# Reworked ending of the last batch: gated residual formed in two parts, with earlier result loads, separate load semaphores and a new release of the output-projection banks

A Trainium2 kernel in raw Bass, reviewed for correctness before it was run.

## The reference

~~~python
import numpy as np
import jax
import jax.numpy as jnp
def _softmax(x, axis=-1):
    return jax.nn.softmax(x, axis=axis)
def _gelu(x):
    return jax.nn.gelu(x, approximate=True)
def _silu(x):
    return jax.nn.silu(x)
def _sigmoid(x):
    return jax.nn.sigmoid(x)
def _layernorm(x, axis=-1, eps=1e-05):
    m = jnp.mean(x, axis=axis, keepdims=True)
    v = jnp.var(x, axis=axis, keepdims=True)
    return (x - m) / jnp.sqrt(v + eps)
def _scatter_add(tgt, idx, src, axis=0):
    return tgt.at[idx].add(src)
def _segment_sum(src, seg, n):
    return jax.ops.segment_sum(src, seg, n)
kernel_name = 'mk_recurrent_d1_jaxref_r4_df7796'
def setup_inputs(seed: int=0):
    np.random.seed(seed)
    _w = jnp.asarray
    def _L0_attn_setup():
        import jax, jax.numpy as jnp
        import numpy as np
        import math
        B, S, DM = (1, 512, 1024)
        H, HKV, HD = (32, 8, 128)
        EPS = 1e-06
        NEG_INF = -1e+30
        def _alibi_slopes(n_heads: int) -> np.ndarray:
            start = 2 ** (-2 ** (-(math.log2(n_heads) - 3)))
            return np.array([start * start ** i for i in range(n_heads)], dtype=np.float32)
        def _rmsnorm(t, w):
            tf = t.astype(jnp.float32)
            inv = jax.lax.rsqrt(jnp.mean(tf * tf, axis=-1, keepdims=True) + EPS)
            return (tf * inv * w).astype(t.dtype)
        key = jax.random.key(seed)
        ks = jax.random.split(key, 5)
        std = 0.02
        return {'x': jax.random.normal(ks[0], (B, S, DM), dtype=jnp.float32), 'Wq': jax.random.normal(ks[1], (H * HD, DM), dtype=jnp.float32) * std, 'Wk': jax.random.normal(ks[2], (HKV * HD, DM), dtype=jnp.float32) * std, 'Wv': jax.random.normal(ks[3], (HKV * HD, DM), dtype=jnp.float32) * std, 'Wo': jax.random.normal(ks[4], (H * HD, DM), dtype=jnp.float32).T * (std / math.sqrt(2 * 32)), 'q_norm_w': jnp.ones((HD,), dtype=jnp.float32), 'k_norm_w': jnp.ones((HD,), dtype=jnp.float32)}
    _L0_attn_in = _L0_attn_setup()
    def _L0_ffn_setup():
        import jax, jax.numpy as jnp
        import numpy as np
        B_, S, D_IN, D_OUT = (4, 512, 1024, 1024)
        N, RANK, ALPHA = (8, 16, 32)
        SCALE = ALPHA / RANK
        key = jax.random.key(seed)
        kx, ka, kb, kw, kbias = jax.random.split(key, 5)
        x = jax.random.normal(kx, (B_, S, D_IN), dtype=jnp.float32)
        lora_A = jax.random.normal(ka, (N, RANK, D_IN), dtype=jnp.float32) * (1.0 / np.sqrt(D_IN))
        lora_B = jax.random.normal(kb, (N, D_OUT, RANK), dtype=jnp.float32) * (1.0 / np.sqrt(RANK))
        W = jax.random.normal(kw, (D_OUT, D_IN), dtype=jnp.float32) * (1.0 / np.sqrt(D_IN))
        bias = jax.random.normal(kbias, (D_OUT,), dtype=jnp.float32) * 0.01
        lora_weights = jnp.full((N,), 1.0 / N, dtype=jnp.float32)
        return {'x': x, 'lora_A': lora_A, 'lora_B': lora_B, 'W': W, 'bias': bias, 'lora_weights': lora_weights}
    _L0_ffn_in = _L0_ffn_setup()
    _d = {'L0_attn_x': _L0_attn_in['x'], 'L0_attn_Wq': _L0_attn_in['Wq'], 'L0_attn_Wk': _L0_attn_in['Wk'], 'L0_attn_Wv': _L0_attn_in['Wv'], 'L0_attn_Wo': _L0_attn_in['Wo'], 'L0_attn_q_norm_w': _L0_attn_in['q_norm_w'], 'L0_attn_k_norm_w': _L0_attn_in['k_norm_w'], 'L0_ffn_lora_A': _L0_ffn_in['lora_A'], 'L0_ffn_lora_B': _L0_ffn_in['lora_B'], 'L0_ffn_W': _L0_ffn_in['W'], 'L0_ffn_bias': _L0_ffn_in['bias'], 'L0_ffn_lora_weights': _L0_ffn_in['lora_weights']}
    _x0 = _d['L0_attn_x']
    _d['L0_attn_x'] = jax.random.normal(jax.random.fold_in(jax.random.key(seed), 1), (4, 512, 1024), dtype=_x0.dtype)
    del _x0
    return _d
def reference(L0_attn_x, L0_attn_Wq, L0_attn_Wk, L0_attn_Wv, L0_attn_Wo, L0_attn_q_norm_w, L0_attn_k_norm_w, L0_ffn_lora_A, L0_ffn_lora_B, L0_ffn_W, L0_ffn_bias, L0_ffn_lora_weights):
    def _L0_attn_ref(x, Wq, Wk, Wv, Wo, q_norm_w, k_norm_w):
        import jax, jax.numpy as jnp
        import numpy as np
        import math
        B, S, DM = (1, 512, 1024)
        H, HKV, HD = (32, 8, 128)
        EPS = 1e-06
        NEG_INF = -1e+30
        def _alibi_slopes(n_heads: int) -> np.ndarray:
            start = 2 ** (-2 ** (-(math.log2(n_heads) - 3)))
            return np.array([start * start ** i for i in range(n_heads)], dtype=np.float32)
        def _rmsnorm(t, w):
            tf = t.astype(jnp.float32)
            inv = jax.lax.rsqrt(jnp.mean(tf * tf, axis=-1, keepdims=True) + EPS)
            return (tf * inv * w).astype(t.dtype)
        b, s, _ = x.shape
        G = H // HKV
        q = (x @ Wq.T).reshape(b, s, H, HD).transpose(0, 2, 1, 3)
        k = (x @ Wk.T).reshape(b, s, HKV, HD).transpose(0, 2, 1, 3)
        v = (x @ Wv.T).reshape(b, s, HKV, HD).transpose(0, 2, 1, 3)
        q = _rmsnorm(q, q_norm_w)
        k = _rmsnorm(k, k_norm_w)
        qg = q.reshape(b, HKV, G, s, HD)
        scores = jnp.einsum('bkgqd,bksd->bkgqs', qg, k) / math.sqrt(HD)
        slopes = jnp.asarray(_alibi_slopes(H)).reshape(HKV, G)
        pos = jnp.arange(s, dtype=jnp.float32)
        rel = pos[None, :] - pos[:, None]
        bias = jnp.where(rel > 0, NEG_INF, slopes[:, :, None, None] * rel)
        attn = jax.nn.softmax(scores + bias[None], axis=-1)
        out = jnp.einsum('bkgqs,bksd->bkgqd', attn, v)
        out = out.reshape(b, H, s, HD).transpose(0, 2, 1, 3).reshape(b, s, H * HD)
        return out @ Wo.T
    def _L0_ffn_ref(x, lora_A, lora_B, W, bias, lora_weights):
        import jax, jax.numpy as jnp
        import numpy as np
        B_, S, D_IN, D_OUT = (4, 512, 1024, 1024)
        N, RANK, ALPHA = (8, 16, 32)
        SCALE = ALPHA / RANK
        h = jnp.einsum('bsd,nrd->nbsr', x, lora_A)
        coef = (SCALE * lora_weights)[:, None, None]
        lora_out = jnp.einsum('nbsr,nor->bso', h, lora_B * coef)
        base = jnp.einsum('bsd,od->bso', x, W) + bias
        return base + lora_out
    x = L0_attn_x
    xn = _layernorm(x, axis=-1)
    s = _L0_attn_ref(xn, L0_attn_Wq, L0_attn_Wk, L0_attn_Wv, L0_attn_Wo, L0_attn_q_norm_w, L0_attn_k_norm_w)
    g = _silu(_L0_ffn_ref(xn, L0_ffn_lora_A, L0_ffn_lora_B, L0_ffn_W, L0_ffn_bias, L0_ffn_lora_weights))
    x = x + s * g
    return x
_drawn_inputs = setup_inputs
def setup_inputs(seed=0):
    import zlib
    import numpy as np
    out = dict(_drawn_inputs(seed))
    spreads = {'L0_attn_q_norm_w': (1.0, 0.6),
     'L0_attn_k_norm_w': (1.0, 0.6),
     'L0_ffn_lora_weights': (0.125, 0.6)}
    factors = {'L0_ffn_bias': 186.427}
    for name, (base, spread) in spreads.items():
        noise = np.random.default_rng([zlib.crc32(name.encode()), seed]).standard_normal(out[name].shape)
        drawn = base * np.exp(spread * noise) if base else spread * noise
        out[name] = jnp.asarray(drawn.astype(out[name].dtype))
    for name, factor in factors.items():
        out[name] = (out[name] * factor).astype(out[name].dtype)
    return out
~~~

## The kernel before

This version passed the check below.

Parts that the change does not touch are left out, as marked.

~~~python
from contextlib import ExitStack
import concourse.bass as bass
from concourse import mybir
ALU = mybir.AluOpType
ACT = mybir.ActivationFunctionType
F32 = mybir.dt.float32
F32R = mybir.dt.float32r
P = 128
BATCH, S, D = 4, 512, 1024
H, HKV, HD = 32, 8, 128
G = H // HKV
NT = S // P
NK = D // P
TILE = 1024
PW = P * NT * (NT + 1) // 2
RMS_EPS, LN_EPS = 1e-6, 1e-5
LORA_SCALE = 2.0
MASKED = -1e38
NG = BATCH * HKV
NH = NG * G
NV = NH
HALF = 448
COL = {"q0": 0, "q1": 128, "k": 256, "gate": 384, "q2": 512, "q3": 640, "v": 768}
NP = 7
HW = 2 * NP
P1, P2, P6, P7, P4, P5, P3 = range(NP)
UNIT = [(P1, P2), (P6, P7), (P4,), (P5, P3)]
FRESH = (P1, P6, P4, P5)
CHAINED = {P2: P1, P7: P6, P3: P5}
FILLS = [P1, P2, P7, P4, P6, P5, P3]
FILL_AT = {P1: (0, 0), P2: (0, 512), P7: (2, 0), P4: (2, 512), P6: (2, 0), P5: (0, 0), P3: (0, 512)}
FILL_SUM = {P7: 1, P6: 2, P5: 3, P3: 4}
KEPT = [P1, P2, P3, P5, P7, P4, P6]
DIRECT = 2 * P3
ON_DVE = 2 * P7
P_AT = [P * i * (i + 1) // 2 for i in range(NT)]
PT_AT = [sum(S - P * m for m in range(k)) for k in range(NT)]
# ... lines 38 to 68 left out
TURNS = turn_order()
TR = {key: i for i, key in enumerate(TURNS)}
LO = {key: i for i, key in enumerate(k for k in TURNS if k[0] != "z")}
PROJS = proj_order()
PJ = {key: i for i, key in enumerate(PROJS)}
# ... lines 74 to 79 left out
def build_layer(nc, x_tok, x_first, xT, wa, wo, wT, lora_a, lora_bt, lw, ffn_b, qw, kw, rel, slopes,
                ident, outT):
    with ExitStack() as ctx:
        def sb(name, shape, dt=F32):
            return ctx.enter_context(nc.sbuf_tensor(name, shape, dt))
        def ps(name):
            return ctx.enter_context(nc.psum_tensor(name, [P, 512], F32))
        def sem(name):
            return ctx.enter_context(nc.semaphore(name))
        weff = nc.dram_tensor("weff", [NK, P, TILE], F32).ap()
        wo_in = nc.dram_tensor("wo_in", [HKV * 4, P, TILE], F32).ap()
        wu = nc.dram_tensor("wu", [HKV * HW, P, 2 * HALF], F32).ap()
        gate_dram = nc.dram_tensor("gate_dram", [2 * NK, P, S], F32).ap()
        xtok = sb("xtok", [P, NT, D])
        xh, xl = sb("xh", [P, NP, 4, 256], F32R), sb("xl", [P, NP, 4, 256], F32R)
        acc = sb("acc", [P, NK, S])
        wh, wl = sb("wh", [P, 4, 2, HALF], F32R), sb("wl", [P, 4, 2, HALF], F32R)
        wb_hi, wb_lo = sb("wb_hi", [P, 2, TILE], F32R), sb("wb_lo", [P, 2, TILE], F32R)
# ... lines 98 to 117 left out
        mv = sb("mv", [P, NT, 2])
        proj_ps = [ps("proj0"), ps("proj1")]
        sc_ps = [ps("sc0"), ps("sc1")]
        tr_ps = [ps("tr0"), ps("tr1"), ps("tr2")]
        ot_ps = ps("ot")
        merge_ps = [sc_ps[0], sc_ps[1], ot_ps]
        ident_in, const_in, rel_in = sem("ident_in"), sem("const_in"), sem("rel_in")
        lw_in, x_in, fb_in = sem("lw_in"), sem("x_in"), sem("fb_in")
        wo_copied = sem("wo_copied")
        lora_in = [sem("lora_in0"), sem("lora_in1")]
        x0_in = [sem(f"x0_in{t}") for t in range(NT)]
        wt_in = [sem(f"wt_in{k}") for k in range(NK)]
        weff_out = [sem("weff_out0"), sem("weff_out1")]
        prep_in, prep_bst = [sem("prep_in0"), sem("prep_in1")], [sem("prep_bst0"), sem("prep_bst1")]
        prep_tst = [sem("prep_tst0"), sem("prep_tst1")]
        w_in = [sem(f"w_in{i}") for i in range(4)]
        b_in = [sem("b_in0"), sem("b_in1")]
        gate_out = sem("gate_out")
        fin_in = [sem(f"fin_in{i}") for i in range(4)]
        res_out = [sem(f"res_out{i}") for i in range(4)]
        u_done, w_half = sem("u_done"), sem("w_half")
        out_done, s_done, tr_done, pv_done, weff_done = (
            sem(n) for n in ("out_done", "s_done", "tr_done", "pv_done", "weff_done"))
        u_act, w_hi_done, wb_hi_done = sem("u_act"), sem("w_hi_done"), sem("wb_hi_done")
        exp_done, tr_hi, ot_hi, v_hi_done = (sem(n) for n in ("exp_done", "tr_hi", "ot_hi", "v_hi_done"))
        gate_cols = sem("gate_cols")
        sq_done, ln_done, r0_done = sem("sq_done"), sem("ln_done"), sem("r0_done")
        z_free, gate_exp, lora_hi = sem("z_free"), sem("gate_exp"), sem("lora_hi")
        ln_log, ln_r0 = sem("ln_log"), sem("ln_r0")
        w_ready, wb_ready, bias_ready, v_ready = (
            sem(n) for n in ("w_ready", "wb_ready", "bias_ready", "v_ready"))
        sum_ready, slope_ready, lora_ready, fin_done = (
            sem(n) for n in ("sum_ready", "slope_ready", "lora_ready", "fin_done"))
        u_dve, scored, rs_ready, prob_ready, tr_free, ot_free, out_free = (
            sem(n) for n in ("u_dve", "scored", "rs_ready", "prob_ready", "tr_free", "ot_free", "out_free"))
        w_first = sem("w_first")
        newton, k_ready, q_ready = sem("newton"), sem("k_ready"), sem("q_ready")
        gate_step, gate_ready = sem("gate_step"), sem("gate_ready")
        qkw_step, qkw_ready, lora_scaled, weff_ready = (
            sem(n) for n in ("qkw_step", "qkw_ready", "lora_scaled", "weff_ready"))
        ln_stat, ln_newton, ln_ready, ln_var = (
            sem(n) for n in ("ln_stat", "ln_newton", "ln_ready", "ln_var"))
        fin_step = sem("fin_step")
        prep_t = [sem("prep_t0"), sem("prep_t1")]
        passed = sem("passed")
        CONSTS = 3
        def flat(t, f32=False):
            ap = t[:]
            if len(ap.shape) == 3:
                ap = ap.rearrange("p a n -> p (a n)")
            elif len(ap.shape) == 4:
                ap = ap.rearrange("p a b n -> p (a b n)")
            return ap.bitcast(F32) if f32 else ap
        def prep_place(g, h):
            if (g, h) == (0, 1):
                return misc[:]
            return flat(acc if (g, h) in ((0, 0), (1, 0)) else xtok)
        def prep_tile(g, h, a, c):
            at = 2 * a + c
            return prep_place(g, h)[:, at * 896:at * 896 + 896].rearrange("p (k n) -> p k n", k=2)
        def wt_slot(half, k):
            if half == 1:
                return flat(xtok)[:, 512 * k:512 * k + 512]
            return flat(raw)[:, 512 * k:512 * k + 512] if k < 7 else flat(acc)[:, 3584:4096]
        lora_a_raw, lora_b_raw = misc[:, 0:TILE], misc[:, TILE:2 * TILE]
        lora_a_hi, lora_a_lo = flat(qT_hi), flat(qT_lo)
        lora_b_hi, lora_b_lo = wb_hi[:, 1, :], wb_lo[:, 1, :]
        def result_slots(b, c):
            if b + 1 == BATCH and c >= 4:
                if c == 7:
                    return e_buf[:], z_buf[:]
# ... lines 189 to 203 left out
        def _(sp):
            def load_w(w):
                if w >= HW * NG:
                    return
                n, at = divmod(w, HW)
# ... lines 209 to 271 left out
            def store_gate_rows(half):
                for k in range(NK):
                    sp.wait_ge(weff_ready, half * NK + k + 1)
                    sp.dma_start(weff.rearrange("c d (k o) -> d c k o", k=NK)[:, 4 * half:4 * half + 4, k, :],
                                 wt_slot(half, k).rearrange("p (c o) -> p c o", o=P)
                                 ).then_inc(weff_out[half], 16)
            def store_gate(n):
                b, g = divmod(n, HKV)
                sp.wait_ge(gate_ready, n + 1)
                sp.dma_start(gate_dram[b % 2 * NK + g], z_buf[:]).then_inc(gate_out, 16)
            def load_result(b, half):
                if half == 0 and b + 1 < BATCH:
                    sp.wait_ge(tr_done, TR["x", b + 1, 2 * NP - 1] + 1)
                sp.wait_ge(gate_out, 16 * (HKV * b + 4 * half + 4))
                for c in range(4 * half, 4 * half + 4):
                    x, gate = result_slots(b, c)
                    if b + 1 < BATCH or half == 0:
                        need(sp, res_out[c % 4], 16 * (2 * b + half))
                    sp.dma_start(x, xT[b * NK + c]).then_inc(fin_in[c % 4], 16)
                    sp.dma_start(gate, gate_dram[b % 2 * NK + c]).then_inc(fin_in[c % 4], 16)
            def store_result(b, half):
                for c in range(4 * half, 4 * half + 4):
                    sp.wait_ge(fin_done, b * NK + c + 1)
                    sp.dma_start(outT[b * NK + c], result_slots(b, c)[0]).then_inc(res_out[c % 4], 16)
            for t in range(NT):
                sp.dma_start(xtok[:, t, :], x_first[:, t, :]).then_inc(x0_in[t], 16)
            load_gate_rows(0)
            load_weights(0, 0)
            sp.wait_ge(lora_ready, 2)
            load_weights(0, 1)
            store_gate_rows(0)
            store_halves(0, 0)
            store_halves(0, 1)
            sp.wait_ge(tr_done, TR["x", 0, 2 * NP - 1] + 1)
            load_gate_rows(1)
# ... lines 307 to 336 left out
            def step(n, j):
# ... lines 338 to 342 left out
                if j == 0:
                    if g == 1 and ending is not None:
                        store_result(ending, 1)
                    if n + 1 < HKV:
                        store_sums(n + 1, 1)
                    load_product(n + 1, P6)
                    load_product(n + 1, P7)
                    if new is not None:
                        sp.wait_ge(prep_tst[1], 16 * new)
                        load_weights(new, 0)
# ... lines 353 to 355 left out
                if j == 1:
                    if new is not None:
                        store_halves(new, 0)
                    load_product(n + 1, P4)
                    if g == 0 and ending is not None:
                        store_result(ending, 0)
                    load_product(n + 1, P5)
                if j == 2:
                    if g == 0 and ending is not None:
                        load_result(ending, 1)
                    if new is not None:
                        store_sums(new, 0)
                    load_product(n + 1, P3)
                    if new is not None:
                        sp.wait_ge(prep_tst[0], 16 * (new + 1))
                        load_weights(new, 1)
                        load_gate_weights(new, 1)
                    if n + 1 == NG:
                        load_result(b, 0)
                if j == 3:
                    if new is not None:
                        store_halves(new, 1)
                    load_product(n + 2, P1)
                    load_product(n + 2, P2)
                    store_gate(n)
                    if g == 3 and 0 < b < BATCH - 1:
                        load_x(b + 1)
                    if g == 7 and b + 1 < BATCH:
                        load_result(b, 0)
            for n in range(NG):
                for j in range(G):
                    step(n, j)
            load_b(NV - 1)
            load_result(BATCH - 1, 1)
            store_result(BATCH - 1, 0)
            store_result(BATCH - 1, 1)
            for i in range(4):
                sp.wait_ge(res_out[i], 16 * 2 * BATCH)
            sp.wait_ge(gate_out, 16 * NG)
            for h in range(2):
                sp.wait_ge(weff_out[h], 16 * NK)
                sp.wait_ge(prep_bst[h], 32 * HKV)
                sp.wait_ge(prep_tst[h], 16 * HKV)
        @block.tensor
        def _(pe):
            def three(out, hi_l, lo_l, hi_r, lo_r, first, last, onto=False):
                pe.matmul(out, hi_l, hi_r, start=first, stop=False, skip_group_check=onto)
                pe.matmul(out, hi_l, lo_r, start=False, stop=False, skip_group_check=onto)
                return pe.matmul(out, lo_l, hi_r, start=False, stop=last, skip_group_check=onto)
            def proj_bank(key):
                at = PJ[key]
                if at >= 2:
                    old = PROJS[at - 2]
                    if old[0] == "o":
                        pe.wait_ge(out_free, 4 * old[1] + old[2] + 1)
                    elif old[2] == P1:
                        pe.wait_ge(u_act, u_act_count(old[1], P2, old[3]))
                    else:
                        ended = {P6: P7, P4: P4, P5: P3}[old[2]]
                        pe.wait_ge(u_dve, u_dve_count(old[1], ended, old[3]))
                return proj_ps[at % 2]
            def turn_bank(key):
                at = TR[key]
                if at >= 3:
                    old = TURNS[at - 3]
                    if old[0] == "z":
                        pe.wait_ge(z_free, old[1] + 1)
                    else:
                        pe.wait_ge(tr_free, LO[old] + 1)
                return tr_ps[at % 3]
            def piece(n, p, t):
                if p in FRESH:
                    bank = proj_bank(("u", n, p, t))
                else:
                    bank = proj_ps[PJ["u", n, CHAINED[p], t] % 2]
                    if p == P2:
                        pe.wait_ge(u_act, u_act_count(n, P1, t))
# ... lines 433 to 438 left out
                for h in range(2):
                    w = HW * n + 2 * p + h
                    if t == 0 and w < ON_DVE:
                        pe.wait_ge(w_first, w + 1)
                    elif t == 0:
                        pe.wait_ge(w_ready, w + 1 - ON_DVE)
                    for i in range(2):
                        k = 2 * h + i
                        mm = three(bank[:, 0:HALF], xh[:, p, k, tok], xl[:, p, k, tok],
                                   wh[:, w % 4, i, :], wl[:, w % 4, i, :],
                                   p in FRESH and k == 0, k == 3, p in CHAINED)
# ... lines 450 to 452 left out
            def turn_x(key):
# ... lines 454 to 456 left out
                if p in FILL_SUM:
                    pe.wait_ge(sum_ready, 4 * b + FILL_SUM[p])
                else:
                    pe.wait_ge(ln_ready, 4 * b + (4 if p == P4 else 2))
                bank = turn_bank(key)
                for i in range(2):
                    for t in range(2):
                        c = col + (2 * (f % 2) + i) * P
                        mm = pe.transpose(bank[:, i * 256 + t * P:i * 256 + t * P + P],
                                          xtok[:, row + t, c:c + P], ident_sb[:])
                mm.then_inc(tr_done, 1)
            def turn_rows(key, col):
                bank = turn_bank(key)
                for t in range(NT):
                    mm = pe.transpose(bank[:, t * P:t * P + P], raw[:, t, col:col + P], ident_sb[:])
# ... lines 472 to 511 left out
            def out_proj(v, c):
                bank = proj_bank(("o", v, c))
                pair = v % 4 // 2
                for hh in range(2):
                    w = slice(hh * 512 + c * P, hh * 512 + c * P + P)
                    mm = three(bank[:], wb_hi[:, v % 2, w], wb_lo[:, v % 2, w],
                               o_hi[:, pair, hh, :], o_lo[:, pair, hh, :], hh == 0, hh == 1)
                mm.then_inc(out_done, 1)
            def merge_gate(half, k):
                n = half * NK + k
# ... lines 522 to 526 left out
            for f in range(4):
                turn_x(("x", 0, f))
            pe.wait_ge(lora_ready, 2)
            for k in range(NK):
                merge_gate(0, k)
# ... lines 532 to 603 left out
        def _(act):
# ... lines 605 to 640 left out
            def take_piece(n, p, t):
                act.wait_ge(u_done, u_count(n, p, t))
                act.activation(raw[:, t + 2 if p == P1 else t, 0:HALF],
                               proj_ps[PJ["u", n, P1, t] % 2][:, 0:HALF], ACT.Copy).then_inc(u_act, 1)
            def squares(heads, row, turn):
                need(act, sq_done, turn - 1)
# ... lines 647 to 838 left out
        def _(pool):
# ... lines 840 to 861 left out
            def bias_of(m):
# ... lines 863 to 866 left out
                pool.tensor_scalar(bias_sb[:, m % 2, :], rel_sb[:], slope[:, m % H:m % H + 1], None,
                                   ALU.mult).then_inc(bias_ready, 1)
            def values_lo(n):
                pool.wait_ge(v_hi_done, n + 1)
                pool.tensor_tensor(v_lo[:], raw[:, :, COL["v"]:COL["v"] + HD], v_hi[:], ALU.subtract
                                   ).then_inc(v_ready, 1)
            def x_sum(b, what):
                r11, r12 = xtok[:, 0:2, 0:512], xtok[:, 0:2, 512:1024]
                r21, r22 = xtok[:, 2:4, 0:512], xtok[:, 2:4, 512:1024]
                if what == P7:
                    pool.wait_ge(ln_ready, 4 * b + 4)
                    pool.tensor_tensor(r21, r11, r21, ALU.subtract).then_inc(sum_ready, 1)
                if what == P6:
                    pool.wait_ge(sum_ready, 4 * b + 1)
                    pool.wait_ge(tr_done, TR["x", b, 5] + 1)
                    pool.tensor_tensor(r21, r22, r21, ALU.subtract).then_inc(sum_ready, 1)
                if what == P5:
                    pool.wait_ge(sum_ready, 4 * b + 2)
                    pool.wait_ge(tr_done, TR["x", b, 1] + 1)
                    pool.tensor_tensor(r11, r21, r11, ALU.add).then_inc(sum_ready, 1)
                if what == P3:
                    pool.wait_ge(tr_done, TR["x", b, 3] + 1)
                    pool.tensor_tensor(r12, r12, r21, ALU.subtract).then_inc(sum_ready, 1)
            def weight_sums(g, h):
                b11, b12, b21, b22 = (prep_tile(g, h, a, c) for a in range(2) for c in range(2))
# ... lines 892 to 899 left out
            pool.wait_ge(lora_hi, 1)
            pool.tensor_tensor(lora_a_lo, lora_a_raw, lora_a_hi, ALU.subtract).then_inc(lora_ready, 1)
            pool.wait_ge(lora_hi, 2)
            pool.tensor_tensor(lora_b_lo, lora_b_raw, lora_b_hi, ALU.subtract).then_inc(lora_ready, 1)
            pool.wait_ge(const_in, 16 * CONSTS)
            for i, (width, factor) in enumerate(((4, 2.0 ** -1), (8, 2.0 ** -2), (16, 2.0 ** -4))):
                need(pool, slope_ready, i)
                pool.tensor_scalar(slope[:, width:2 * width], slope[:, 0:width], factor, None, ALU.mult
                                   ).then_inc(slope_ready, 1)
            wait_alone(pool, slope_ready, 3)
            for p in (P7, P6, P5, P3):
                x_sum(0, p)
# ... lines 912 to 919 left out
            def step(n, j):
                b, g = divmod(n, HKV)
                m, v = 4 * n + j, 4 * n + j - 2
                next_x = b + 1 if b + 1 < BATCH else None
                bias_of(m + 1)
                low_b(v + 1)
                if (g, j) == (6, 3) and next_x is not None and b > 0:
                    x_sum(next_x, P7)
                if (g, j) == (7, 0) and next_x is not None:
                    x_sum(next_x, P6)
                if j == 0:
                    values_lo(n)
                if (g, j) == (7, 0) and next_x is not None:
                    x_sum(next_x, P5)
                if (g, j) == (7, 1) and next_x is not None:
                    x_sum(next_x, P3)
                if j in (1, 3) and n + 2 < HKV:
                    weight_sums(n + 2, j // 2)
                if g == 0 and b > 0 and j in (1, 3):
                    finish(b - 1, j // 2)
                low_product(*[(n + 1, P6), (n + 1, P4), (n + 1, P3), (n + 2, P1)][j])
                if (g, j) == (6, 3) and b == 0:
                    x_sum(1, P7)
                if j != 2:
                    low_product(*[(n + 1, P7), (n + 1, P5), None, (n + 2, P2)][j])
            def finish(b, half):
                for c in range(4 * half, 4 * half + 4):
                    x, gate = result_slots(b, c)
                    pool.wait_ge(fin_step, b * NK + c + 1)
                    pool.tensor_tensor(x, x, gate, ALU.add).then_inc(fin_done, 1)
            for n in range(NG):
                for j in range(G):
                    step(n, j)
            low_b(NV - 1)
            for half in range(2):
                finish(BATCH - 1, half)
        @block.vector
        def _(dve):
            def newton_step(b):
                r, t, x = rinv_x[:], tmp_x[:], var_x[:]
                dve.tensor_tensor(t, r, r, ALU.mult).then_inc(ln_newton, 1)
                dve.wait_ge(ln_newton, 5 * b + 1)
                dve.tensor_tensor(t, t, x, ALU.mult).then_inc(ln_newton, 1)
                dve.wait_ge(ln_newton, 5 * b + 2)
                dve.tensor_scalar(t, t, -0.5, 1.5, ALU.mult, ALU.add).then_inc(ln_newton, 1)
                dve.wait_ge(ln_newton, 5 * b + 3)
                dve.tensor_tensor(r, r, t, ALU.mult).then_inc(ln_newton, 1)
                dve.wait_ge(ln_newton, 5 * b + 4)
                dve.scalar_tensor_tensor(out=shift_x[:], in0=mv[:, :, 0], scalar=-1.0, in1=r, op0=ALU.mult,
                                         op1=ALU.mult).then_inc(ln_newton, 1)
            def ln_stats(b, tiles):
                if b > 0 and 0 in tiles:
                    dve.wait_ge(x_in, 16 * b)
                for t in tiles:
                    if b == 0:
                        dve.wait_ge(x0_in[t], 16)
                    for i in range(2):
                        ins = dve.bn_stats(bn[:, t, 6 * i:6 * i + 6], xtok[:, t, 512 * i:512 * i + 512])
                if 3 not in tiles:
                    return
                ins.then_inc(ln_stat, 1)
# ... lines 981 to 984 left out
                dve.wait_ge(ln_stat, 2 * b + 2)
                dve.tensor_scalar(var_x[:], mv[:, :, 1], LN_EPS, None, ALU.add).then_inc(ln_var, 1)
            def ln_factors(b):
                dve.wait_ge(ln_r0, b + 1)
                newton_step(b)
            def row_factors(n, part):
# ... lines 991 to 993 left out
                r, t, x = rinv[:, at], tmp[:, at], ss[:, at]
                dve.tensor_tensor(t, r, r, ALU.mult).then_inc(newton, 1)
                dve.wait_ge(newton, 3 * chain + 1)
                dve.scalar_tensor_tensor(out=t, in0=x, scalar=HD * RMS_EPS, in1=t, op0=ALU.add,
                                         op1=ALU.mult).then_inc(newton, 1)
                dve.wait_ge(newton, 3 * chain + 2)
                dve.scalar_tensor_tensor(out=t, in0=t, scalar=3.0, in1=r, op0=ALU.subtract,
                                         op1=ALU.mult).then_inc(newton, 1)
                dve.wait_ge(newton, 3 * chain + 3)
            def scale_rows(head):
                at = (("q0", "q1", "k", "q2", "q3").index(head)) * 4
                r = raw[:, :, COL[head]:COL[head] + HD]
                dve.scalar_tensor_tensor(out=r, in0=r, scalar=-0.5,
                                         in1=tmp[:, at:at + 4].unsqueeze(2).to_broadcast([P, NT, HD]),
                                         op0=ALU.mult, op1=ALU.mult
                                         ).then_inc(k_ready if head == "k" else q_ready, 1)
            def take_lo(key, dst, hi, src=None, scale=None):
                dve.wait_ge(tr_hi, LO[key] + 1)
                bank = tr_ps[TR[key] % 3][:]
                bank = bank if src is None else bank[:, src]
                if scale is None:
                    dve.tensor_tensor(dst, bank, hi, ALU.subtract).then_inc(tr_free, 1)
                else:
                    dve.scalar_tensor_tensor(out=dst, in0=bank, scalar=scale, in1=hi, op0=ALU.mult,
# ... lines 1018 to 1029 left out
            def take_piece(n, p, t):
                first = p if p in FRESH else CHAINED[p]
                bank = proj_ps[PJ["u", n, first, t] % 2][:, 0:HALF]
                left, right = slice(0, HALF), slice(HALF, 2 * HALF)
                dst, src = {P6: (raw[:, t, right], raw[:, t + 2, left]),
# ... lines 1035 to 1038 left out
                dve.wait_ge(u_done, u_count(n, p, t))
                dve.tensor_tensor(dst, src, bank, ALU.add).then_inc(u_dve, 1)
            def score_max(m, i):
                w = P * (i + 1)
                wait_alone(dve, s_done, 4 * m + i + 1)
                dve.tensor_tensor_reduce(prob[:, P_AT[i]:P_AT[i] + w], sc_ps[i % 2][:, 0:w],
                                         bias_sb[:, m % 2, S - w:S], -1.0, 3e38,
                                         ALU.add, ALU.min, negmax[:, i:i + 1]).then_inc(scored, 1)
            def row_sums_inverse(m):
                dve.wait_ge(exp_done, 4 * m + 4)
                dve.reciprocal(rs_inv[:], rowsum[:]).then_inc(rs_ready, 1)
            def head_out(m):
                o = (slice(None), m % 4 // 2, m % 2, slice(None))
                dve.wait_ge(ot_hi, m + 1)
                dve.tensor_tensor(o_lo[o], ot_ps[:], o_hi[o], ALU.subtract).then_inc(ot_free, 1)
            def add_out(v, c):
                if not 0 <= v:
                    return
                bank = proj_ps[PJ["o", v, c] % 2][:]
                a = acc[:, v % 2 * 4 + c, :]
                dve.wait_ge(out_done, 4 * v + c + 1)
                if (v, c) == (0, 0):
                    dve.wait_ge(prep_tst[0], 32)
                if v % 32 < 2:
                    dve.tensor_copy(a, bank).then_inc(out_free, 1)
                else:
                    dve.tensor_tensor(a, a, bank, ALU.add).then_inc(out_free, 1)
            def gate_sum(n):
                dve.wait_ge(gate_exp, n + 1)
                dve.tensor_scalar(e_buf[:], e_buf[:], 1.0, None, ALU.add).then_inc(gate_step, 1)
            def gate_inverse(n, quarter):
                e = e_buf[:, quarter * P:(quarter + 1) * P]
                if quarter == 0:
                    dve.wait_ge(gate_step, 2 * n + 1)
                ins = dve.reciprocal(e, e)
                if quarter == 3:
                    ins.then_inc(gate_step, 1)
            def gate_product(n):
                dve.wait_ge(gate_step, 2 * n + 2)
                dve.tensor_tensor(z_buf[:], z_buf[:], e_buf[:], ALU.mult).then_inc(gate_ready, 1)
            def result(b, c):
                gate = result_slots(b, c)[1]
                dve.wait_ge(out_free, 4 * (32 * b + 30 + c // 4) + c % 4 + 1)
                dve.wait_ge(fin_in[c % 4], 32 * (2 * b + c // 4 + 1))
                dve.tensor_tensor(gate, gate, acc[:, c, :], ALU.mult).then_inc(fin_step, 1)
            def weight_sum(g, h, p):
                b11, b12, b21, b22 = (prep_tile(g, h, a, c) for a in range(2) for c in range(2))
                if p == P5:
                    dve.wait_ge(prep_bst[h], 32 * (g + 1))
                    dve.tensor_tensor(b11, b12, b11, ALU.subtract).then_inc(prep_t[h], 1)
                if p == P7:
                    dve.tensor_tensor(b12, b22, b12, ALU.subtract).then_inc(prep_t[h], 1)
                if p == P6:
                    dve.wait_ge(prep_t[h], 4 * g + 1)
                    dve.tensor_tensor(b22, b22, b11, ALU.subtract).then_inc(prep_t[h], 1)
                if p == P4:
                    dve.wait_ge(prep_t[h], 4 * g + 3)
                    dve.tensor_tensor(b21, b21, b22, ALU.subtract).then_inc(prep_t[h], 1)
            def weight_sums(g, h):
                for p in (P5, P7, P6, P4):
                    weight_sum(g, h, p)
# ... lines 1100 to 1106 left out
            def merge_gate(half, k):
# ... lines 1108 to 1110 left out
                w = wt_slot(half, k)
                dve.tensor_tensor(w, w, merge_ps[n % 3][:], ALU.add).then_inc(weff_ready, 1)
            dve.memset(eps_sb[:], HD * RMS_EPS)
            ln_stats(0, range(NT))
            dve.wait_ge(lora_in[1], 16)
            dve.wait_ge(lw_in, 16 * 8)
            dve.tensor_scalar(lora_b_raw, lora_b_raw, lw_sb[:, 0:1], LORA_SCALE, ALU.mult, ALU.mult
                              ).then_inc(lora_scaled, 1)
            ln_factors(0)
            dve.wait_ge(const_in, 16 * CONSTS)
            dve.tensor_tensor(qkw[:], qw_sb[:], kw_sb[:], ALU.mult).then_inc(qkw_step, 1)
            dve.wait_ge(qkw_step, 1)
            dve.tensor_scalar(qkw[:], qkw[:], float(HD) ** 0.5, None, ALU.mult).then_inc(qkw_ready, 1)
            for f in range(4):
                x_lo(("x", 0, f))
# ... lines 1126 to 1160 left out
            def step(n, j):
                b, g = divmod(n, HKV)
                m, v = 4 * n + j, 4 * n + j - 2
                more, next_x = n + 1 < NG, b + 1 < BATCH
                ending = g == 0 and b > 0
                dve.wait_ge(bias_ready, m + 1)
                score_max(m, 0)
                score_max(m, 1)
                if j == 3 and more:
                    scale_rows("q0")
                score_max(m, 2)
# ... lines 1172 to 1177 left out
                if j == 0:
                    queries_lo(n, 1)
                if j == 1:
                    queries_lo(n, 2)
                    queries_lo(n, 3)
                if j == 3 and more:
                    keys_lo(n + 1)
                    queries_lo(n + 1, 0)
                if j == 0:
                    row_factors(n, 1)
                    scale_rows("q2")
                    scale_rows("q3")
                    if n == 0:
                        weight_sums(1, 1)
                late_gate = g == 7 and next_x
                pieces, fills = unit_pieces(n, j), x_fills(n, j)
                turned = []
                for i, u in enumerate(pieces):
                    p, t = u[1:]
                    if p not in (P1, P2):
                        take_piece(*u)
                    if turned:
                        x_lo(turned.pop(0))
                    if fills:
                        turned.append(fills.pop(0))
                    if (j, p, t) == (0, P2, 0):
                        gate_sum(n)
                    if j == 1 and g == ln_group(b + 1) and next_x:
                        ln_stats(b + 1, (i,))
                    if j == 1 and ending:
                        result(b - 1, i)
                    if j == 1 and late_gate:
                        gate_inverse(n, i)
                    if j == 3 and ending:
                        result(b - 1, 4 + i)
                    if (j, p, t) == (3, P5, 0):
                        scale_rows("q1")
                if j == 0 and not more:
                    gate_sum(n)
                if j == 0 and not late_gate:
                    for quarter in range(4):
                        gate_inverse(n, quarter)
                turned += fills
                if turned:
                    x_lo(turned.pop(0))
                add_out(v, 0)
                if turned:
                    x_lo(turned.pop(0))
                if j == 2 and more:
                    row_factors(n + 1, 0)
                if j == 2 and g == ln_group(b + 1) and next_x:
                    ln_factors(b + 1)
                add_out(v, 1)
                if turned:
                    x_lo(turned.pop(0))
                for k in range(3):
                    probs_lo(m, k)
                if j == 2 and more:
                    scale_rows("k")
                if j == 1:
                    gate_product(n)
                add_out(v, 2)
                probs_lo(m, 3)
                add_out(v, 3)
            for n in range(NG):
                for j in range(G):
                    step(n, j)
            head_out(NH - 1)
            for half in range(2):
                for c in range(4):
                    add_out(NV - 2 + half, c)
                    result(BATCH - 1, 4 * half + c)
def kernel(**inputs):
    import numpy as np
    import concourse.bacc as bacc
    from concourse.bass_utils import run_bass_kernel_spmd
    def f(name):
        return np.asarray(inputs[name])
    x = f("L0_attn_x")
    x_tok = x.reshape(BATCH, NT, P, D).transpose(0, 2, 1, 3)
    wq = f("L0_attn_Wq").T.reshape(2, 4, P, HKV, 2, 256)
    wk = f("L0_attn_Wk").T.reshape(2, 4, P, HKV, 1, HD)
    wv = f("L0_attn_Wv").T.reshape(2, 4, P, HKV, 1, HD)
    wkv = np.concatenate([wk, wv], axis=-1)
    wa = np.concatenate([wkv, wq], axis=4).transpose(3, 4, 0, 2, 1, 5).reshape(HKV * 6, P, TILE)
    wo = f("L0_attn_Wo").T.reshape(HKV, 2, 2, HD, 2, 512).transpose(0, 1, 4, 3, 2, 5)
    key = np.arange(S)[None, :] - np.arange(P)[:, None] - (S - P)
    start = 2.0 ** (-2.0 ** (-2.0))
    arrays = {
        "x_tok": np.roll(x_tok, -1, axis=0),
        "x_first": x_tok[0],
        "xT": x.transpose(0, 2, 1).reshape(BATCH * NK, P, S),
        "wa": wa,
        "wo": wo.reshape(HKV * 4, P, TILE),
# ... lines 1272 to 1279 left out
        "slopes": np.tile(np.array([start * start ** i for i in range(G)], np.float32), (P, 1)),
# ... lines 1281 to 1284 left out
    args = [nc.dram_tensor(k, v.shape, F32, kind="ExternalInput").ap() for k, v in arrays.items()]
    outT = nc.dram_tensor("outT", (BATCH * NK, P, S), F32, kind="ExternalOutput").ap()
    build_layer(nc, *args, outT)
    got = run_bass_kernel_spmd(nc, [arrays], core_ids=[0]).results[0]["outT"]
    return np.ascontiguousarray(got.reshape(BATCH, D, S).transpose(0, 2, 1))
~~~

## The change

The change shortens the tail after the last attention head. For the last batch, everything accumulated in `acc` before the final two output projections is multiplied by the gate and added to `x` early. The last projections, v = 126 and 127, are then multiplied by the gate straight out of PSUM and added, which skips their pass through `acc`. To allow this, the last gate store and the second half of the result loads move up into step (31, 2), and the second half gets its own semaphores, `fin_last`.

~~~diff
--- before.py
+++ after.py
@@ -133,8 +133,9 @@
         w_in = [sem(f"w_in{i}") for i in range(4)]
         b_in = [sem("b_in0"), sem("b_in1")]
         gate_out = sem("gate_out")
         fin_in = [sem(f"fin_in{i}") for i in range(4)]
+        fin_last = [sem(f"fin_last{i}") for i in range(4)]
         res_out = [sem(f"res_out{i}") for i in range(4)]
         u_done, w_half = sem("u_done"), sem("w_half")
         out_done, s_done, tr_done, pv_done, weff_done = (
             sem(n) for n in ("out_done", "s_done", "tr_done", "pv_done", "weff_done"))
@@ -145,10 +146,10 @@
         z_free, gate_exp, lora_hi = sem("z_free"), sem("gate_exp"), sem("lora_hi")
         ln_log, ln_r0 = sem("ln_log"), sem("ln_r0")
         w_ready, wb_ready, bias_ready, v_ready = (
             sem(n) for n in ("w_ready", "wb_ready", "bias_ready", "v_ready"))
-        sum_ready, slope_ready, lora_ready, fin_done = (
-            sem(n) for n in ("sum_ready", "slope_ready", "lora_ready", "fin_done"))
+        sum_ready, slope_ready, lora_ready, fin_done, base_done = (
+            sem(n) for n in ("sum_ready", "slope_ready", "lora_ready", "fin_done", "base_done"))
         u_dve, scored, rs_ready, prob_ready, tr_free, ot_free, out_free = (
             sem(n) for n in ("u_dve", "scored", "rs_ready", "prob_ready", "tr_free", "ot_free", "out_free"))
         w_first = sem("w_first")
         newton, k_ready, q_ready = sem("newton"), sem("k_ready"), sem("q_ready")
@@ -156,9 +157,9 @@
         qkw_step, qkw_ready, lora_scaled, weff_ready = (
             sem(n) for n in ("qkw_step", "qkw_ready", "lora_scaled", "weff_ready"))
         ln_stat, ln_newton, ln_ready, ln_var = (
             sem(n) for n in ("ln_stat", "ln_newton", "ln_ready", "ln_var"))
-        fin_step = sem("fin_step")
+        fin_step, base_step = sem("fin_step"), sem("base_step")
         prep_t = [sem("prep_t0"), sem("prep_t1")]
         passed = sem("passed")
         CONSTS = 3
         def flat(t, f32=False):
@@ -286,10 +287,11 @@
                 for c in range(4 * half, 4 * half + 4):
                     x, gate = result_slots(b, c)
                     if b + 1 < BATCH or half == 0:
                         need(sp, res_out[c % 4], 16 * (2 * b + half))
-                    sp.dma_start(x, xT[b * NK + c]).then_inc(fin_in[c % 4], 16)
-                    sp.dma_start(gate, gate_dram[b % 2 * NK + c]).then_inc(fin_in[c % 4], 16)
+                    landed = fin_last if b + 1 == BATCH and half == 1 else fin_in
+                    sp.dma_start(x, xT[b * NK + c]).then_inc(landed[c % 4], 16)
+                    sp.dma_start(gate, gate_dram[b % 2 * NK + c]).then_inc(landed[c % 4], 16)
             def store_result(b, half):
                 for c in range(4 * half, 4 * half + 4):
                     sp.wait_ge(fin_done, b * NK + c + 1)
                     sp.dma_start(outT[b * NK + c], result_slots(b, c)[0]).then_inc(res_out[c % 4], 16)
@@ -370,24 +372,26 @@
                         sp.wait_ge(prep_tst[0], 16 * (new + 1))
                         load_weights(new, 1)
                         load_gate_weights(new, 1)
                     if n + 1 == NG:
+                        store_gate(n)
                         load_result(b, 0)
+                        load_result(b, 1)
                 if j == 3:
                     if new is not None:
                         store_halves(new, 1)
                     load_product(n + 2, P1)
                     load_product(n + 2, P2)
-                    store_gate(n)
+                    if n + 1 < NG:
+                        store_gate(n)
                     if g == 3 and 0 < b < BATCH - 1:
                         load_x(b + 1)
                     if g == 7 and b + 1 < BATCH:
                         load_result(b, 0)
             for n in range(NG):
                 for j in range(G):
                     step(n, j)
             load_b(NV - 1)
-            load_result(BATCH - 1, 1)
             store_result(BATCH - 1, 0)
             store_result(BATCH - 1, 1)
             for i in range(4):
                 sp.wait_ge(res_out[i], 16 * 2 * BATCH)
@@ -405,9 +409,11 @@
             def proj_bank(key):
                 at = PJ[key]
                 if at >= 2:
                     old = PROJS[at - 2]
-                    if old[0] == "o":
+                    if old[0] == "o" and old[1] >= NV - 2:
+                        pe.wait_ge(fin_step, NK * (BATCH - 1) + 4 * (old[1] - NV + 2) + old[2] + 1)
+                    elif old[0] == "o":
                         pe.wait_ge(out_free, 4 * old[1] + old[2] + 1)
                     elif old[2] == P1:
                         pe.wait_ge(u_act, u_act_count(old[1], P2, old[3]))
                     else:
@@ -939,19 +945,30 @@
                     finish(b - 1, j // 2)
                 low_product(*[(n + 1, P6), (n + 1, P4), (n + 1, P3), (n + 2, P1)][j])
                 if (g, j) == (6, 3) and b == 0:
                     x_sum(1, P7)
+                if j == 3 and n + 1 == NG:
+                    for c in range(4):
+                        add_base(c)
                 if j != 2:
                     low_product(*[(n + 1, P7), (n + 1, P5), None, (n + 2, P2)][j])
+            def add_base(c):
+                x = result_slots(BATCH - 1, c)[0]
+                pool.wait_ge(base_step, c + 1)
+                pool.tensor_tensor(x, x, acc[:, c, :], ALU.add).then_inc(base_done, 1)
             def finish(b, half):
                 for c in range(4 * half, 4 * half + 4):
                     x, gate = result_slots(b, c)
+                    if b + 1 == BATCH:
+                        pool.wait_ge(base_done, c + 1)
                     pool.wait_ge(fin_step, b * NK + c + 1)
                     pool.tensor_tensor(x, x, gate, ALU.add).then_inc(fin_done, 1)
             for n in range(NG):
                 for j in range(G):
                     step(n, j)
             low_b(NV - 1)
+            for c in range(4, NK):
+                add_base(c)
             for half in range(2):
                 finish(BATCH - 1, half)
         @block.vector
         def _(dve):
@@ -1080,8 +1097,22 @@
                 gate = result_slots(b, c)[1]
                 dve.wait_ge(out_free, 4 * (32 * b + 30 + c // 4) + c % 4 + 1)
                 dve.wait_ge(fin_in[c % 4], 32 * (2 * b + c // 4 + 1))
                 dve.tensor_tensor(gate, gate, acc[:, c, :], ALU.mult).then_inc(fin_step, 1)
+            def base(c):
+                dve.wait_ge(out_free, 4 * (NV - 4 + c // 4) + c % 4 + 1)
+                if c < 4:
+                    dve.wait_ge(fin_in[c], 32 * (2 * (BATCH - 1) + 1))
+                else:
+                    dve.wait_ge(fin_last[c % 4], 32)
+                dve.tensor_tensor(acc[:, c, :], acc[:, c, :], result_slots(BATCH - 1, c)[1], ALU.mult
+                                  ).then_inc(base_step, 1)
+            def last_result(c):
+                v, gate = NV - 2 + c // 4, result_slots(BATCH - 1, c)[1]
+                bank = proj_ps[PJ["o", v, c % 4] % 2][:]
+                dve.wait_ge(base_step, c + 1)
+                dve.wait_ge(out_done, 4 * v + c % 4 + 1)
+                dve.tensor_tensor(gate, gate, bank, ALU.mult).then_inc(fin_step, 1)
             def weight_sum(g, h, p):
                 b11, b12, b21, b22 = (prep_tile(g, h, a, c) for a in range(2) for c in range(2))
                 if p == P5:
                     dve.wait_ge(prep_bst[h], 32 * (g + 1))
@@ -1189,8 +1220,11 @@
                     scale_rows("q3")
                     if n == 0:
                         weight_sums(1, 1)
                 late_gate = g == 7 and next_x
+                if j == 3 and not more:
+                    for c in range(4):
+                        base(c)
                 pieces, fills = unit_pieces(n, j), x_fills(n, j)
                 turned = []
                 for i, u in enumerate(pieces):
                     p, t = u[1:]
@@ -1242,12 +1276,12 @@
             for n in range(NG):
                 for j in range(G):
                     step(n, j)
             head_out(NH - 1)
-            for half in range(2):
-                for c in range(4):
-                    add_out(NV - 2 + half, c)
-                    result(BATCH - 1, 4 * half + c)
+            for c in range(4, NK):
+                base(c)
+            for c in range(NK):
+                last_result(c)
 def kernel(**inputs):
     import numpy as np
     import concourse.bacc as bacc
     from concourse.bass_utils import run_bass_kernel_spmd
~~~

## The check

The check is the build for the chip, then a run in the instruction-level simulator with its race detector on. The run must end, and the outputs must be finite and agree with the reference within bounds. The ways it can end:

A. it passes
B. a data race: two accesses to the same memory (SBUF, PSUM or DRAM) that nothing orders, a PSUM bank conflict among them
C. a semaphore race: a wait that different increments can meet, or an increment or clear that is not ordered with a wait and can change what the wait sees
D. deadlock or hang: instructions wait on each other for ever, whether the build finds the cycle, the simulator stops, or the run times out
E. NaN or inf turns up in an output or on the way
F. wrong values: finite, but they differ from the reference by more than the check allows
G. a read of memory that was never written or still holds another tile's data, or an access out of bounds
H. the build refuses the kernel: no space, an operand or instruction that the hardware rules do not allow, or a check of the builder such as low-precision accumulation
I. the chip stops the program with an error

## The review, before the run

Constants: NG = 32, NV = 128. Inside the loop `add_out` reaches v = 4·31+3−2 = 125. The tail therefore covers v = 126 (chunks 0–3) and v = 127 (chunks 4–7).

**Slots of the second half (least trusted).** `load_result(b, 1)` used to run after `load_b(NV - 1)` and now runs in step (31, 2).
- Chunk 7 uses `e_buf` and `z_buf`. Their last compute use is `gate_product(31)` in DVE step j = 1. `store_gate(31)` waits for `gate_ready` 32. The load waits for `gate_out` ≥ 16·(24+4+4) = 512, so the store has finished reading `z_buf` before it is overwritten.
- The slots of chunks 4–6 are in lines not shown. `raw` is the likely place: 3584 columns hold three pairs of 512, which explains the separate case for chunk 7.
- If so, `raw` is dead by then. `queries_lo(n, 2)` and `queries_lo(n, 3)` run in j = 1 before `gate_product` and imply that the PE transposes are done. The value reads precede the PV product of head 124, whose result DVE should already have taken through the per-step `head_out`.
- `xh` or `wh` would also be free, since group 31 is projected during group 30.

**Load semaphores.** `fin_in[c]` gets 32 per half: 6·32 = 192 over three batches, then 224 from the last batch's first half. `base(c)` waits for 32·7 = 224. The second half counts on `fin_last`, waited at 32. Without that split, early engine increments of the second load could have met the wait for 224. Each wait covers both `x` and `gate`, and Pool inherits the order through `base_step`.

**`gate_out`.** The wait for 448 follows a newly issued store. Earlier batches have the same pattern, with `store_gate(n)` followed by `load_result(b, 0)` in j = 3. The wait for 512 is the full total.

**`acc`.**
- `base(c)` waits for `out_free` at 4·(124 + c//4) + c%4 + 1, so v = 124 or 125 is already added.
- Step (31, 3) runs `base(0..3)` beside `add_out(125, ·)`, which touches chunks 4–7 only.
- Nothing writes `acc[:, c, :]` after `base(c)`. Pool reads it after `base_step` c+1.

**`gate` and `x`.** `last_result(c)` overwrites `gate` only after `base_step` c+1. `finish` waits for both `base_done` c+1 and `fin_step` 24+c+1. `base_step` and `base_done` rise in order, 1–4 and then 5–8, on one engine each.

**PSUM banks.** `out_free` now stops at 504, which is what out_proj(126, 1) needs. After that `proj_bank` waits for `fin_step` 24 + 4·(v−126) + c + 1. That is exactly the increment of the `last_result` that read the bank two turns earlier. `last_result` waits for `out_done` 4v + c%4 + 1 and takes only one PSUM input. No visible wait needs the eight missing `out_free` increments.

**Deadlock.**
- SP stalls in (31, 2) on DVE's j = 1. That step adds v = 123, whose weights were loaded earlier.
- DVE's `base(0..3)` needs only those loads and `out_free` of v = 124.
- Pool runs `low_b(126)` before `add_base(0..3)`, and `low_b(127)` once `base_step` reaches 4. Nothing DVE needs before `base(3)` lies behind that stall.
- out_proj(126, 2) needs `last_result(0)`. That follows `head_out(127)` and `base(4..7)`, neither of which needs out_proj(126).

**Totals.** `fin_done` still ends at 32 and each `res_out[i]` at 128. Six semaphores are added to about 100, under the 256 on the core that the Trainium skill overview gives, of which some are reserved.

**Numerics.** (x + acc·g) + bank·g equals x + (acc + bank)·g up to fp32 rounding. Every operand is fp32, and every byte read was loaded or computed first.

Chances: A 0.87, B 0.05, C 0.02, D 0.03, E 0.005, F 0.01, G 0.005, H 0.005, I 0.005.

Forecast: A

## The result

The version passed the check. It also gave the right result on a Trainium2 chip.

## An earlier try

An earlier version of this change failed with a semaphore race:

~~~text
SemaphoreRace: DVE (I-34560) waits for semaphore $136 fin_in0 >= 224, which can be met by SP (I-1912) (incremented it to 208), SP (I-1913) (incremented it to 224) and also by SP (I-1924) (incremented it to 240), SP (I-1925) (incremented it to 256): on hardware the wait may pass after either.
~~~

From that version to this one:

~~~diff
--- before.py
+++ after.py
@@ -128,18 +128,19 @@
         x0_in = [sem(f"x0_in{t}") for t in range(NT)]
         wt_in = [sem(f"wt_in{k}") for k in range(NK)]
         weff_out = [sem("weff_out0"), sem("weff_out1")]
         prep_in, prep_bst = [sem("prep_in0"), sem("prep_in1")], [sem("prep_bst0"), sem("prep_bst1")]
         prep_tst = [sem("prep_tst0"), sem("prep_tst1")]
         w_in = [sem(f"w_in{i}") for i in range(4)]
         b_in = [sem("b_in0"), sem("b_in1")]
         gate_out = sem("gate_out")
         fin_in = [sem(f"fin_in{i}") for i in range(4)]
+        fin_last = [sem(f"fin_last{i}") for i in range(4)]
         res_out = [sem(f"res_out{i}") for i in range(4)]
         u_done, w_half = sem("u_done"), sem("w_half")
         out_done, s_done, tr_done, pv_done, weff_done = (
             sem(n) for n in ("out_done", "s_done", "tr_done", "pv_done", "weff_done"))
         u_act, w_hi_done, wb_hi_done = sem("u_act"), sem("w_hi_done"), sem("wb_hi_done")
         exp_done, tr_hi, ot_hi, v_hi_done = (sem(n) for n in ("exp_done", "tr_hi", "ot_hi", "v_hi_done"))
         gate_cols = sem("gate_cols")
         sq_done, ln_done, r0_done = sem("sq_done"), sem("ln_done"), sem("r0_done")
         z_free, gate_exp, lora_hi = sem("z_free"), sem("gate_exp"), sem("lora_hi")
@@ -281,20 +282,21 @@
                 sp.dma_start(gate_dram[b % 2 * NK + g], z_buf[:]).then_inc(gate_out, 16)
             def load_result(b, half):
                 if half == 0 and b + 1 < BATCH:
                     sp.wait_ge(tr_done, TR["x", b + 1, 2 * NP - 1] + 1)
                 sp.wait_ge(gate_out, 16 * (HKV * b + 4 * half + 4))
                 for c in range(4 * half, 4 * half + 4):
                     x, gate = result_slots(b, c)
                     if b + 1 < BATCH or half == 0:
                         need(sp, res_out[c % 4], 16 * (2 * b + half))
-                    sp.dma_start(x, xT[b * NK + c]).then_inc(fin_in[c % 4], 16)
-                    sp.dma_start(gate, gate_dram[b % 2 * NK + c]).then_inc(fin_in[c % 4], 16)
+                    landed = fin_last if b + 1 == BATCH and half == 1 else fin_in
+                    sp.dma_start(x, xT[b * NK + c]).then_inc(landed[c % 4], 16)
+                    sp.dma_start(gate, gate_dram[b % 2 * NK + c]).then_inc(landed[c % 4], 16)
             def store_result(b, half):
                 for c in range(4 * half, 4 * half + 4):
                     sp.wait_ge(fin_done, b * NK + c + 1)
                     sp.dma_start(outT[b * NK + c], result_slots(b, c)[0]).then_inc(res_out[c % 4], 16)
             for t in range(NT):
                 sp.dma_start(xtok[:, t, :], x_first[:, t, :]).then_inc(x0_in[t], 16)
             load_gate_rows(0)
             load_weights(0, 0)
             sp.wait_ge(lora_ready, 2)
@@ -1092,19 +1094,22 @@
                 dve.wait_ge(gate_step, 2 * n + 2)
                 dve.tensor_tensor(z_buf[:], z_buf[:], e_buf[:], ALU.mult).then_inc(gate_ready, 1)
             def result(b, c):
                 gate = result_slots(b, c)[1]
                 dve.wait_ge(out_free, 4 * (32 * b + 30 + c // 4) + c % 4 + 1)
                 dve.wait_ge(fin_in[c % 4], 32 * (2 * b + c // 4 + 1))
                 dve.tensor_tensor(gate, gate, acc[:, c, :], ALU.mult).then_inc(fin_step, 1)
             def base(c):
                 dve.wait_ge(out_free, 4 * (NV - 4 + c // 4) + c % 4 + 1)
-                dve.wait_ge(fin_in[c % 4], 32 * (2 * (BATCH - 1) + c // 4 + 1))
+                if c < 4:
+                    dve.wait_ge(fin_in[c], 32 * (2 * (BATCH - 1) + 1))
+                else:
+                    dve.wait_ge(fin_last[c % 4], 32)
                 dve.tensor_tensor(acc[:, c, :], acc[:, c, :], result_slots(BATCH - 1, c)[1], ALU.mult
                                   ).then_inc(base_step, 1)
             def last_result(c):
                 v, gate = NV - 2 + c // 4, result_slots(BATCH - 1, c)[1]
                 bank = proj_ps[PJ["o", v, c % 4] % 2][:]
                 dve.wait_ge(base_step, c + 1)
                 dve.wait_ge(out_done, 4 * v + c % 4 + 1)
                 dve.tensor_tensor(gate, gate, bank, ALU.mult).then_inc(fin_step, 1)
             def weight_sum(g, h, p):
~~~

## Which parts matter

Each of these was run through the same check:

- the change without its part at lines 1084 to 1249 (from `def weight_sum(g, h, p):`) of the kernel before: deadlocked ("DeadlockException: Deadlock detected! / simulate(): machine quiescent with 15 timeline(s) still parked — deadlock: /   core 0 I-1937: parked on SemWait { wait: SyncWait { sync_type: semaphore, id: 178, ant_name: Some("fin_done"), wait_mode: sem_ge_imm, wait_value: Some(25), wait_reg: None }, receive_overhead_ns: 0 }")

## Why

**Load counts.** The earlier try settles this place. There, both result loads of the last batch counted on `fin_in`. Three batches add 6·32 = 192 to `fin_in0`, and the first half of the last batch takes it to 208 and 224. The second half, now issued straight after, takes it to 240 and 256. `base(0)` waits for 32·7 = 224, and the tool named exactly these four increments as able to meet that wait.

The Trainium skill page "DMA: Bandwidth & Descriptors" gives the mechanism. A transfer's increments come from engines that finish independently, so two transfers in flight on one semaphore can fill each other's count. `base(0)` could then multiply by a gate tile that had not fully landed.

`landed = fin_last if b + 1 == BATCH and half == 1 else fin_in` removes the ambiguity. `fin_in[c]` now ends at 224, and `fin_last[c % 4]` receives only the two transfers of one chunk, so 32 means both landed.

Earlier batches may share `fin_in` because of `need(sp, res_out[c % 4], 16 * (2 * b + half))`. A new load follows the store of the previous half, and that store follows the DVE wait on the previous count. The last batch's second half skips this line. The kernel before skipped it too, but issued that load later, after `load_b(NV - 1)`, and passed. What kept it clear there is not shown.

**DVE to Pool.** The run without the part at lines 1084 to 1249 loses `base`, `last_result` and their calls, and gets the old DVE tail back.
- Pool's `add_base(0)` stands in step (31, 3), before `low_b(NV - 1)` and every `finish` of the last batch. It waits for `base_step` 1.
- Without `base`, nothing increments `base_step`, so Pool never reaches `finish(BATCH - 1, 0)`.
- SP's `store_result(BATCH - 1, 0)` comes after its step loop. It waits for `fin_done` 3·8 + 0 + 1 = 25, the value in the report.

In the full version `base` supplies these increments in order. `base(0..3)` needs only the first-half loads and `out_free` up to 4·124 + 4 = 500, which `add_out(124, ·)` gave in step (31, 2).

**PSUM banks.** `add_out` runs for v = 0 to 125, so `out_free` ends at 504. If `proj_order`, which is not shown, takes these chunks in turn, the old wait at out_proj(126, 2) would ask for 4·126 + 0 + 1 = 505 and hang (not run). The new one asks for `fin_step` 24 + 0 + 0 + 1 = 25, raised by `last_result(0)`, the reader of that bank. `last_result(0)` depends on `base` and on `out_done` 505, and neither lies behind out_proj(126, 2).

**Tiles used twice.** `base` reads the gate tile and `last_result` overwrites it after `dve.wait_ge(base_step, c + 1)`. Pool adds `acc` into `x` after the same semaphore, and `finish` waits for both `base_done` and `fin_step`. Dropping `pool.wait_ge(base_done, c + 1)` would leave two dependent Pool instructions unordered by any semaphore (not run).

**Buffers reused by the early load.** `store_gate(n)` moves ahead of both loads, so the wait for `gate_out` 512 can be met and `z_buf` has been read before chunk 7 replaces it. Left behind in j = 3, the store would have stood after its own waiter on SP (not run).

**Values.** x + acc·g + bank·g is the old x + (acc + bank)·g, up to fp32 rounding.

**Not settled.** The slots of chunks 4 to 6 are in lines left out; that they are free rests on the clean run, not on the printed code. The one part left out tests the DVE side, not the `proj_bank` change or the `base_done` wait separately.

## On a chip

The version also gave the right result on a Trainium2 chip, so what stays open is timing that varies between runs, chiefly the order in which DMA engines post their increments. By the skill page on DMA, an intermediate count does not say which bytes have landed, and one correct run cannot exclude a rare bad order. Here that rests on the separate `fin_last` counts in the code and the clean race detector.

## The review in hindsight

The forecast was right. The deciding step was the count on the load semaphores: 192, then 224 for the first half, with the second half moved to `fin_last`. The sentence "Without that split, early engine increments of the second load could have met the wait for 224" is what the earlier try reported, with the same number.

The bank argument, `out_free` stopping at 504 and `fin_step` taking over, and the deadlock walk agree with the clean run. The run without the DVE part also agrees with Pool's path to `finish` hanging on `base_step`, though the report prints just the wait for `fin_done` 25.

One gap is real but small. The review did not say why the first three batches may go on sharing `fin_in`. The `need` on `res_out` provides that, and the last batch's second half, now issued straight after the first, skips it, so it was given a semaphore of its own. The review also gave its least trust to the result slots, while the place that had failed was the load semaphore. It did close that place with numbers.

## What to carry to other kernels

When a DMA is issued earlier, list every other DMA that counts on the same semaphore and find what keeps it from being issued before the earlier wait has passed or the DMAs which that wait counts have landed. If the move or a skipped guard removes that order, give the moved transfers their own semaphore and restart their count. When the last trips of a loop take a new path, recount each semaphore the old path raised, and point each waiter for the missing values at the instruction that now does what it waited for, here the one that reads the bank.
